# A change to a kernel

A Trainium2 kernel in raw Bass. Each change is traced through the code before it is run; then its result is given, and at the end why.

## The inputs

The reference program's inputs, by name, type and shape:

~~~text
r_user_idx: int32 [2048]
r_context_idx: int32 [2048, 3]
L0_rec_edge_index: int32 [2, 200000]
L0_rec_user_emb: float32 [12500, 64]
L0_rec_service_emb: float32 [12500, 64]
L0_rec_W1: float32 [64, 128]
L0_rec_att_src1: float32 [2, 64]
L0_rec_att_dst1: float32 [2, 64]
L0_rec_b1: float32 [128]
L0_rec_W2: float32 [128, 64]
L0_rec_att_src2: float32 [1, 64]
L0_rec_att_dst2: float32 [1, 64]
L0_rec_b2: float32 [64]
L0_rec_fc_w: float32 [256, 12500]
L0_rec_fc_b: float32 [12500]
~~~

## The kernel

This version passes the check below. Parts that the changes do not touch are left out, as marked.

~~~python
from contextlib import ExitStack, contextmanager
import numpy as np
import concourse.bass as bass
from concourse import mybir
F32 = mybir.dt.float32
F32R = mybir.dt.float32r
I32 = mybir.dt.int32
BF16 = mybir.dt.bfloat16
ALU = mybir.AluOpType
ACT = mybir.ActivationFunctionType
AX = mybir.AxisListType
P = 128
NODES = 12500
EDGES = 200000
D = 64
HEADS1, HEADS2 = 2, 1
BATCH = 2048
CTX = 3
SLOPE = 0.2
EPS = 1e-16
NEG = -1e30
NODE_BITS = 14
FIELD = (1 << NODE_BITS) - 1
NODE_AT = NODE_BITS + 1
TAG = 1 << (NODE_AT + NODE_BITS)
DUMMY = NODES << NODE_AT | TAG | 1
COLS = 2048
# ... lines 28 to 30 left out
IN_PARTS = 125
# ... lines 32 to 37 left out
ROWS = 64
GROUPS = 2 * (-(-(EDGES + NODES) // (P * ROWS * 2)))
TILES = GROUPS * ROWS
CHUNK = 4
CHUNKS = -(-(NODES + P) // (CHUNK * P))
ASKED = BATCH * CTX
WIDTH = CHUNKS * CHUNK * P
CHUNKS2 = -(-(ASKED + P) // (CHUNK * P))
WIDTH2 = CHUNKS2 * CHUNK * P
GRANULE = 4
ROWS2 = 32
PER_TILE = P // GRANULE
# ... lines 50 to 55 stand in the diff
LOADS = D + 1
ROW1 = LOADS + 2 * HEADS1
ROW2 = LOADS + 2 * HEADS2
class Mem:
    def __init__(self, nc, stack, stage):
        self.nc, self.stack, self.stage = nc, stack, stage
    def sbuf(self, name, shape, dtype=F32):
        return self.stack.enter_context(self.nc.sbuf_tensor(f"{self.stage}_{name}", shape, dtype))
    def psum(self, name, shape, dtype=F32):
        return self.stack.enter_context(self.nc.psum_tensor(f"{self.stage}_{name}", shape, dtype))
    def sem(self, name):
        return self.stack.enter_context(self.nc.semaphore(f"{self.stage}_{name}"))
class Steps:
    def __init__(self, eng, sem, base=0):
        self.eng, self.sem, self.base, self.n = eng, sem, base, 0
    def did(self, ins):
        ins.then_inc(self.sem, 1)
        self.n += 1
        return self.n
    def settle(self, n=None):
        self.eng.wait_ge(self.sem, self.base + (self.n if n is None else n))
    def then(self, ins):
        self.did(ins)
        self.settle()
def as_float(bits):
    return float(np.array(bits, np.int32).view(np.float32))
def weights_and_sort(nc, dram, keep):
    with ExitStack() as stack:
# ... lines 84 to 93 left out
        per = NODES // IN_PARTS
        table = m.sbuf("table", [IN_PARTS, per, ROW1])
        nodes = m.sbuf("nodes", [IN_PARTS, per, D])
# ... lines 97 to 105 left out
        turned = m.psum("turned", [P, COLS])
# ... lines 107 to 110 left out
        turned_nodes = [ps_w1t, ps_w2t]
# ... lines 112 to 128 left out
        ident = keep["ident"]
# ... lines 130 to 135 left out
        step = m.sem("step")
# ... lines 137 to 157 left out
        block = stack.enter_context(nc.Block())
        banks = COLS // BANK
        back_order = [b for h in range(banks // 2) for b in (banks // 2 + h, h)]
        def bank(b, size=BANK):
# ... lines 162 to 284 left out
            nc.tensor.matmul(ps_count[:, 1, 0:1], keep["before"][:, :], asked_until[:, P - 1:P], start=True, stop=True
                             ).then_inc(counted, 1)
# ... lines 287 to 317 left out
        def _(dve):
# ... lines 319 to 334 left out
                look.then(v.tensor_scalar(keep["before"][:, :], keep["lane"][:, :], part_float[:, 0:1], None,
                                          ALU.is_gt))
# ... lines 337 to 381 left out
            def exchange_then_turn(to, of, dist):
                for b in back_order:
                    a = pairs(of[:, bank(b)], dist)
                    compare(pairs(to[:, bank(b)], dist), a[LOW], a[HIGH], LOW, HIGH).then_inc(before_turn, 1)
# ... lines 386 to 392 left out
            def exchange_turned_back(to, n):
                for h in range(banks // 2):
                    dve.wait_ge(upper_ready, (n - 1) * (banks + banks // 2) + banks + h + 1)
                    dve.wait_ge(after_turn, (2 * n - 1) * banks + back_order.index(h) + 1)
# ... lines 397 to 400 left out
            for k in range(1, COL_BITS):
# ... lines 402 to 410 left out
                for j in reversed(range(k)):
# ... lines 412 to 420 left out
                    at, other = other, at
            for k in range(COL_BITS, COL_BITS + PART_BITS + 1):
                n = k - COL_BITS
                if n == 0:
                    mine.then(v.tensor_scalar(key_a[:, :], at[:, :], turn[:, 0:1], None, ALU.mult))
                    at = key_a
                else:
# ... lines 428 to 430 left out
                    of = turned
                    for j in reversed(range(n)):
                        to = key_b if (j % 2 == 0) else key_a
# ... lines 434 to 439 left out
                        of = to
                    if n == 1:
                        dve.sem_inc(before_turn, banks)
                    at = turned
                for j in reversed(range(COL_BITS)):
                    to = key_a if (at is not key_a) else key_b
                    if at is turned:
                        exchange_turned_back(to, n)
                    else:
                        exchange(to, at, 1 << j)
# ... lines 450 to 540 stand in the diff
        more = m.sbuf("more", [P, SHIFTS * GRANULE], I32)
        code = m.sbuf("code", [P, SHIFTS * GRANULE], I32)
        codes = m.sbuf("codes", [P, SHIFTS * GRANULE])
# ... lines 544 to 546 left out
        row = m.sbuf("row", [P, P])
# ... lines 548 to 550 left out
        loop = m.sbuf("loop", [P, P])
        first = m.sbuf("first", [P, 1])
        marks = m.sbuf("marks", [P, 3, P], BF16)
        turned = m.psum("turned", [P, 2, P])
        turned_first = m.psum("turned_first", [1, P])
        more_in = m.sem("more_in")
        step = m.sem("step")
        indexed = m.sem("indexed")
        turned_all = m.sem("turned_all")
        copied = m.sem("copied")
        marks_in = m.sem("marks_in")
        block = stack.enter_context(nc.Block())
        groups_in = P // ROWS2
        own = slice(GRANULE, GRANULE + P)
# ... lines 565 to 570 left out
        def _(sp):
            flat = dram["granules"].tensor
            for b in each_batch(sp):
                if b:
                    sp.wait_ge(copied, b)
                    sp.dma_start(more[:, :], bass.AP(tensor=flat, offset=b * P * P - GRANULE,
                                                     ap=[[P, P], [1, SHIFTS * GRANULE]])).then_inc(more_in, 16)
                sp.wait_ge(indexed, b + 1)
                for h in range(groups_in):
                    sp.dma_start(keep["marks2"][:, :, b * groups_in + h, :], marks[h * ROWS2:(h + 1) * ROWS2, :, :]
                                 ).then_inc(marks_in, 16)
                sp.wait_ge(marks_in, 16 * groups_in * (b + 1))
        @block.vector
        def _(dve):
            v = nc.vector
            mine = Steps(dve, step)
            for b in each_batch(dve):
                if b:
                    dve.wait_ge(more_in, 16 * b)
                    dve.wait_ge(marks_in, 16 * groups_in * b)
# ... lines 591 to 616 left out
                dve.sem_inc(indexed, 1)
                dve.wait_ge(turned_all, b + 1)
                tiles = slice(b * P, (b + 1) * P)
                mine.did(v.tensor_copy(keep["rows"][:, tiles], turned[:, 0, :]))
                mine.did(v.tensor_copy(keep["places"][:, tiles], turned[:, 1, :]))
                mine.then(v.tensor_copy(keep["window"][0:1, tiles], turned_first[:, :]))
                dve.sem_inc(copied, 1)
        @block.tensor
        def _(pe):
            for b in each_batch(pe):
                pe.wait_ge(indexed, b + 1)
                if b:
                    pe.wait_ge(copied, b)
                nc.tensor.transpose(turned[:, 0, :], row[:, :], keep["ident"][:, :])
                nc.tensor.transpose(turned[:, 1, :], place[:, :], keep["ident"][:, :])
                nc.tensor.transpose(turned_first[:, :], first[:, :], keep["ident"][:, :]).then_inc(turned_all, 1)
def clamp_indices(v, mine, idx, place, below):
    mine.then(v.tensor_copy(place[:, :], idx[:, :]))
# ... lines 635 to 641 stand in the diff
        x = scratch[:, n * COLS:(n + 1) * COLS]
        return x if dtype is F32 else x.bitcast(dtype)
    keys, low, edge, node = (wide(n, I32) for n in range(4))
    edges, nodes, asks, loops, others, state = (wide(n) for n in range(4, 10))
    until, need, own_row, row = wide(10), wide(11), wide(0), wide(4, I32)
    code, packed = wide(5, I32), wide(6, I32)
    room = scratch[:, 7 * COLS:12 * COLS].bitcast(BF16)
# ... lines 649 to 656 left out
    parts = m.sbuf("parts", [P, 4], BF16)
# ... lines 658 to 667 left out
    ps_parts = ps_choose[:, 8:8 + 4 * SHIFTS].rearrange("p (s c) -> p s c", c=4)
    ps_line = ps_choose[0:1, 256:256 + P]
    keys_in = m.sem("keys_in")
# ... lines 671 to 676 stand in the diff
    granules_out = m.sem("granules_out")
    counted = m.sem("counted")
    totals_ready = m.sem("totals_ready")
    onehots_ready = m.sem("onehots_ready")
    parts_ready = m.sem("parts_ready")
    bounds_ready = m.sem("bounds_ready")
    spread = m.sem("spread")
# ... lines 684 to 691 stand in the diff
        nc.gpsimd.iota(wanted[:, :], [[1, SHIFTS]], base=-1, channel_multiplier=PER_TILE,
                       allow_small_or_imprecise_dtypes=True).then_inc(consts, 1)
    def fetch(pool):
        pool.wait_ge(chosen_ready, 1)
        pool.wait_ge(granules_out, 16)
        for n in range(SHIFTS):
            nc.gpsimd.indirect_dma_start(
                keep["keys2"][:, n * GRANULE:(n + 1) * GRANULE], None, dram["granules"],
                bass.IndirectOffsetOnAxis(ap=keep["chosen"][:, n:n + 1], axis=0)).then_inc(chosen_in, 16)
        pool.wait_ge(chosen_in, 16 * SHIFTS)
    def tensor(pe):
        pe.wait_ge(scanned, 1)
        nc.tensor.matmul(ps_offset, keep["before"][:, :], until[:, COLS - 1:COLS], start=True, stop=True)
        nc.tensor.transpose(ps_line, state[:, COLS - 1:COLS], keep["ident"][:, :]).then_inc(turned, 1)
        pe.wait_ge(limited, 1)
        nc.tensor.matmul(ps_limit, line[0:1, 3, 0:P], keep["ones"][0:1, 0:1], start=True, stop=True).then_inc(turned, 1)
        pe.wait_ge(counted, 1)
        nc.tensor.matmul(ps_totals[:, 0:1], keep["before"][:, :], granules_until[:, per - 1:per], start=True, stop=True)
        nc.tensor.matmul(ps_totals[:, 1:2], keep["ones"][:, :], granules_until[:, per - 1:per], start=True, stop=True
                         ).then_inc(totals_ready, 1)
        pe.wait_ge(onehots_ready, 1)
        for n in range(SHIFTS):
            t = nc.tensor.matmul(ps_parts[:, n, :], above[:, n, :], parts[:, :], start=True, stop=True)
        t.then_inc(parts_ready, 1)
        for n in range(SHIFTS):
            if n >= SLOTS:
                pe.wait_ge(ranked, n - SLOTS + 1)
# ... lines 719 to 724 stand in the diff
            if n >= 2:
                act.wait_ge(ranked, n - 1)
            nc.scalar.activation(spare[:, n % 2, :], ps_free[n % SLOTS][:, :], ACT.Sign, bias=bounds[:, 0, n:n + 1], scale=-1.0,
                                 accum_out=counts[:, n:n + 1]).then_inc(ranked, 1)
    def vector(dve):
        v = nc.vector
        mine = Steps(dve, step)
        dve.wait_ge(keys_in, 16)
        mine.did(v.tensor_scalar(low, keys, (1 << NODE_AT) - 1, None, ALU.bitwise_and))
        mine.did(v.tensor_scalar(edge, keys, 1, FIELD, ALU.logical_shift_right, ALU.bitwise_and))
        mine.did(v.tensor_scalar(node, keys, NODE_AT, FIELD, ALU.logical_shift_right, ALU.bitwise_and))
        mine.settle()
        mine.did(v.tensor_scalar(asks, low, 0.0, None, ALU.is_equal))
# ... lines 738 to 749 stand in the diff
        mine.did(v.tensor_scalar(line[:, 1, 0:P], ps_line, 1.0, None, ALU.is_equal))
        mine.did(v.tensor_scalar(few[:, 0:1], ps_offset, 2.0, None, ALU.mult))
        mine.settle()
# ... lines 753 to 758 stand in the diff
        mine.did(v.tensor_copy(few[:, 1:2], ps_limit))
        mine.then(v.tensor_copy(row, own_row))
        mine.then(v.tensor_scalar(need, state, few[:, 1:2], few[:, 0:1], ALU.is_ge, ALU.add))
        mine.did(v.scalar_tensor_tensor(out=code, in0=until, scalar=2.0, in1=need, op0=ALU.mult, op1=ALU.add))
# ... lines 763 to 769 left out
        dve.sem_inc(packed_ready, 1)
        dve.sem_inc(counted, 1)
# ... lines 772 to 791 left out
        for n, to in enumerate((above, below)):
# ... lines 793 to 797 left out
        dve.sem_inc(onehots_ready, 1)
        dve.wait_ge(parts_ready, 1)
        mine.then(v.scalar_tensor_tensor(out=bounds[:, 1, :], in0=ps_parts[:, :, 0], scalar=64.0, in1=wanted[:, :],
                                         op0=ALU.mult, op1=ALU.subtract))
        mine.then(v.tensor_tensor(bounds[:, 1, :], ps_parts[:, :, 1], bounds[:, 1, :], ALU.add))
        mine.then(v.tensor_scalar(bounds[:, 0, :], bounds[:, 1, :], -1.0, 0.5 - centre, ALU.mult, ALU.add))
        dve.sem_inc(bounds_ready, 1)
        mine.did(v.tensor_copy(valid[:, :], ps_parts[:, :, 3]))
        mine.did(v.tensor_scalar(ids[:, :], ps_parts[:, :, 2], float(per), per / 2 - (GRANULES - 1), ALU.mult, ALU.add))
        mine.did(v.tensor_scalar(all_ids[:, :], wanted[:, :], 0.0, float(GRANULES), ALU.is_lt, ALU.mult))
# ... lines 808 to 814 stand in the diff
        mine.then(v.tensor_scalar(ids[:, :], ids[:, :], float(GRANULES - 1), few[:, 7:8], ALU.add, ALU.mult))
        mine.then(v.scalar_tensor_tensor(out=keep["chosen"][:, :], in0=all_ids[:, :], scalar=few[:, 5:6],
                                         in1=ids[:, :], op0=ALU.mult, op1=ALU.add))
        mine.then(v.scalar_tensor_tensor(out=few[:, 6:7], in0=few[:, 3:4], scalar=few[:, 7:8], in1=few[:, 5:6],
                                         op0=ALU.mult, op1=ALU.add))
        size_of = ROWS2 * PER_TILE
        mine.then(v.scalar_tensor_tensor(out=few_bits[:, 3:4], in0=few[:, 5:6], scalar=float(TILES * PER_TILE - 1),
                                         in1=few[:, 6:7], op0=ALU.mult, op1=ALU.add))
        mine.then(v.tensor_scalar(few_bits[:, 3:4], few_bits[:, 3:4], float(size_of - 1), None, ALU.add))
# ... lines 824 to 831 stand in the diff
@contextmanager
def only_if(eng, group, count):
    with eng.If(count > group):
# ... lines 835 to 848 stand in the diff
        both = 2 * heads
        width = LOADS + both
        fetched = m.sbuf("fetched", [P, 2 * rows, width])
        rows_now = m.sbuf("rows_now", [P, 2 * rows], I32)
        places_now = m.sbuf("places_now", [P, rows])
        weights_now = m.sbuf("weights_now", [P, heads, rows])
        onehot = m.sbuf("onehot", [P, SLOTS, heads, P])
        own_loop = m.sbuf("own_loop", [rows, heads, P])
        first = m.sbuf("first", [rows, P])
        last = m.sbuf("last", [rows, P])
# ... lines 859 to 869 left out
        weight = m.sbuf("weight", [rows, heads, P])
        old = m.sbuf("old", [1, heads])
        factor = m.sbuf("factor", [1, heads])
# ... lines 873 to 875 left out
        ps_sum = [m.psum(f"ps_sum{s}", [P, 512]) for s in range(SLOTS)]
        lane_close = ps_weights[:, 256:256 + P]
        turned_weights = ps_weights[:, 0:heads * rows].rearrange("p (h r) -> p h r", h=heads)
# ... lines 879 to 883 left out
        rows_copied = m.sem("rows_copied")
# ... lines 885 to 889 left out
        exponents_ready = m.sem("exponents_ready")
        weights_ready = m.sem("weights_ready")
        weights_turned = m.sem("weights_turned")
        weights_copied = m.sem("weights_copied")
        step = m.sem("step")
        lane_copied = m.sem("lane_copied")
        pe_passed = m.sem("pe_passed")
        pool_passed = m.sem("pool_passed")
# ... lines 898 to 904 stand in the diff
            if meanwhile:
# ... lines 906 to 915 stand in the diff
                            fetched[:, r, :], None, table,
                            bass.IndirectOffsetOnAxis(ap=rows_now[:, r:r + 1], axis=0)).then_inc(landed[half], 16)
            each_group(pool, 2, groups_most, always, count, two_groups)
            if meanwhile:
                meanwhile["fetch"](pool)
        if meanwhile:
            @block.sync
            def _(sp):
                meanwhile["sync"](sp)
        @block.tensor
        def _(pe):
            ident = keep["ident"]
            pe.sem_inc(summed, 2 * rows)
            if meanwhile:
                meanwhile["tensor"](pe)
            def two_groups(i):
                for half in range(2):
                    group = 2 * i + half
                    wait_alone(pe, landed[half], (i + 1) * (16 * rows), pe_passed)
# ... lines 935 to 938 left out
                    wait_alone(pe, tails_ready, group + 1, pe_passed)
# ... lines 940 to 944 left out
                    wait_alone(pe, carry_ready, group + 1, pe_passed)
                    nc.tensor.transpose(turned_carry[:, 0:both], carry[:, 0:rows], ident[0:both, 0:both])
                    nc.tensor.transpose(turned_carry[:, both:3 * heads], carry_back[:, 1:rows + 1],
                                        ident[0:heads, 0:heads]).then_inc(carry_turned, 1)
                    wait_alone(pe, weights_ready, group + 1, pe_passed)
                    for h in range(heads):
                        nc.tensor.transpose(turned_weights[:, h, :], weight[:, h, :], ident[0:rows, 0:rows])
                    nc.tensor.matmul(ps_factor, keep["ones"][0:1, 0:LOADS], factor[:, :], start=True, stop=True
                                     ).then_inc(weights_turned, 1)
                    for r in range(rows):
                        pe.wait_ge(onehot_ready, group * rows + (r + 1))
                        pe.wait_ge(added, group * rows + (r + 1))
                        nc.tensor.matmul(ps_sum[r % SLOTS][0:LOADS, 0:heads * P],
                                         fetched[:, half * rows + r, 0:LOADS],
                                         onehot[:, r % SLOTS].rearrange("p h c -> p (h c)"),
                                         start=True, stop=True).then_inc(summed, 1)
            each_group(pe, 2, groups_most, always, count, two_groups)
        @block.scalar
# ... lines 963 to 976 stand in the diff
            if meanwhile:
                meanwhile["vector"](dve)
            v.tensor_copy(lane_close, keep["lane"][:, :]).then_inc(lane_copied, 1)
# ... lines 980 to 986 stand in the diff
                mine = Steps(dve, step, group * steps)
                starts, ends = (marks[:, x, bass.ds(group, 1), :].rearrange("r o e -> r (o e)") for x in range(2))
                mine.did(v.tensor_tensor_scan(first[:, :], starts, starts, 0.0, ALU.min, ALU.min))
                mine.did(v.tensor_tensor_scan(last[:, ::-1], ends, ends, 0.0, ALU.min, ALU.min))
                dve.wait_ge(scores_turned, group + 1)
# ... lines 992 to 1011 left out
                dve.sem_inc(tails_ready, 1)
                dve.wait_ge(tails_turned, group + 1)
# ... lines 1014 to 1021 left out
                dve.sem_inc(carry_ready, 1)
                dve.wait_ge(carry_turned, group + 1)
# ... lines 1024 to 1049 left out
                dve.sem_inc(exponents_ready, 1)
                dve.wait_ge(weights_copied, group + 1)
                def add_run(q):
                    dve.wait_ge(summed, group * rows + (2 * rows + q + 1))
                    dve.wait_ge(added, group * rows + (SLOTS + q))
# ... lines 1055 to 1104 left out
        rows = m.sbuf("rows", [P, slots, CHUNK, ROW2])
# ... lines 1106 to 1111 left out
        pool_passed = m.sem("pool_passed")
# ... lines 1113 to 1118 left out
        rows_ready = m.sem("rows_ready")
        rows_copied = m.sem("rows_copied")
        ones_set = m.sem("ones_set")
        stored = [m.sem(f"stored{s}") for s in range(slots)]
        block = stack.enter_context(nc.Block())
        @block.gpsimd
        def _(pool):
            def step(i, k, j):
                if not (isinstance(i, int) and i < turn):
                    wait_alone(pool, divided, i - (turn - 1), pool_passed)
                for h in range(HEADS1):
                    pool.dma_start(inverse[h * D:(h + 1) * D, j, :],
                                   dram["inverses"][h:h + 1, bass.ds(i * size, size)].to_broadcast([D, size])
                                   ).then_inc(inverses_in[j], 16)
            pool.wait_ge(spread_out, 16)
            each_turn(pool, step)
# ... lines 1135 to 1184 left out
        def _(act):
            def copy_rows(i, k, j):
                slot = slot_of[j]
                act.wait_ge(rows_ready, i + 1)
                wait_past(act, stored[slot], 16 * chunks_in_slot_before(k, j))
                nc.scalar.copy(rows[:, slot, :, 0:D], ps_rows[slot][:, :, 0:D])
                nc.scalar.copy(rows[:, slot, :, LOADS:ROW2], ps_rows[slot][:, :, LOADS:ROW2]
                               ).then_inc(rows_copied, 1)
            def step(i, k, j):
                slot = slot_of[j]
                act.wait_ge(below_ready, i + 1)
                nc.scalar.activation(above[:, slot, :], mean[:, slot, :], ACT.Relu, bias=keep["b1"][:, 0:1])
                nc.scalar.activation(below[:, slot, :], below[:, slot, :], ACT.Exp).then_inc(parts_ready, 1)
                if not (isinstance(i, int) and i < 2):
                    copy_rows(i - 2, k - 1 if j < 2 else k, (j - 2) % turn)
            act.wait_ge(ones_set, 1)
            each_turn(act, step)
            copy_rows(CHUNKS - 2, turns - 1, turn - 2)
            copy_rows(CHUNKS - 1, turns - 1, turn - 1)
        @block.sync
        def _(sp):
            weights_row = acc[D:D + 1, :, :].rearrange("o h n -> o (h n)").rearrange("o (p c) -> o p c", p=P)
            sp.dma_start(spread[:, :], weights_row).then_inc(spread_in, 16)
            sp.wait_ge(inverted, 1)
            sp.dma_start(dram["inverses"].rearrange("h n -> (h n)").rearrange("(p c) -> p c", p=P), spread[:, :]
                         ).then_inc(spread_out, 16)
            table = dram["table2"].rearrange("(n b p) c -> p n b c", b=CHUNK, p=P)
            def step(i, k, j):
                sp.wait_ge(rows_copied, i + 1)
                sp.dma_start(table[:, bass.ds(i, 1)].rearrange("p o b c -> p (o b) c"), rows[:, slot_of[j], :, :]
                             ).then_inc(stored[slot_of[j]], 16)
            each_turn(sp, step)
            for s in range(slots):
                sp.wait_ge(stored[s], 16 * turns * slot_of.count(s))
# ... lines 1219 to 1224 left out
        rows = m.sbuf("rows", [P, slots, CHUNK, D])
        turned = [m.psum(f"turned{s}", [P, CHUNK, P]) for s in range(slots)]
# ... lines 1227 to 1230 left out
        rows_ready = m.sem("rows_ready")
        stored = [m.sem(f"stored{s}") for s in range(slots)]
        block = stack.enter_context(nc.Block())
        @block.tensor
        def _(pe):
            for i in range(CHUNKS2):
                if i >= slots:
                    pe.wait_ge(divided, i - slots + 1)
                for b in range(CHUNK):
                    at = (i * CHUNK + b) * P
                    t = nc.tensor.transpose(turned[i % slots][:, b, 0:LOADS], acc[:, 0, at:at + P],
                                            keep["ident"][0:LOADS, 0:LOADS])
                t.then_inc(part_turned, 1)
# ... lines 1244 to 1268 left out
        def _(sp):
            nodes = dram["nodes"].rearrange("(n b p) c -> p n b c", b=CHUNK, p=P)
            for i in range(CHUNKS2):
                sp.wait_ge(rows_ready, i + 1)
                sp.dma_start(nodes[:, i], rows[:, i % slots]).then_inc(stored[i % slots], 16)
            for s in range(slots):
                sp.wait_ge(stored[s], 16 * len(range(s, CHUNKS2, slots)))
def dense_layer(nc, dram, keep, out):
    with ExitStack() as stack:
        m = Mem(nc, stack, "dense")
        tiles = BATCH // P
        parts = CTX + 1
        deep = parts * D // P
        cols = 500
# ... lines 1283 to 1298 left out
        turned = [m.psum(f"turned{s}", [P, 2 * deep, P]) for s in range(2)]
# ... lines 1300 to 1304 left out
        step = m.sem("step")
# ... lines 1306 to 1315 left out
        block = stack.enter_context(nc.Block())
# ... lines 1317 to 1321 left out
        def _(sp):
            sp.dma_start(idx[:, :], dram["user_idx"].rearrange("(p t) -> p t", p=P)).then_inc(idx_in, 16)
            for s in range(pieces):
                sp.dma_start(raw[:, :, piece(s)], w_v[:, :, piece(s)]).then_inc(piece_in[s], 16)
            with sp.Fori(0, spans) as c:
                for t in range(tiles):
                    sp.wait_ge(biased, c * per_span + (t + 1) * pieces)
                    sp.dma_start(out_v[:, t, bass.ds(c * span, span)], results[:, t % ring, :]
                                 ).then_inc(stored[t % ring], 16)
            for s in range(ring):
                sp.wait_ge(stored[s], 16 * spans * tiles // ring)
# ... lines 1333 to 1405 left out
        def _(pool):
            pool.wait_ge(idx_ready, 1)
            for t in range(tiles):
                if t >= 2:
                    pool.wait_ge(x_turned, t - 1)
                for c in range(parts):
                    row = keep["ranks"][:, t * CTX + c - 1:t * CTX + c] if c else idx[:, t:t + 1]
                    nc.gpsimd.indirect_dma_start(
                        gathered[:, t % 2, c * D:(c + 1) * D], None, dram["nodes"] if c else dram["user"],
                        bass.IndirectOffsetOnAxis(ap=row, axis=0)).then_inc(landed[t % 2], 16)
        @block.tensor
        def _(pe):
            def turn_x(t):
                pe.wait_ge(landed[t % 2], 16 * parts * (t // 2 + 1))
# ... lines 1420 to 1425 left out
            def products(c, slot, first=False):
                if not first:
                    pe.wait_ge(w_split, (c + 1) * pieces)
                for t in range(tiles):
# ... lines 1430 to 1433 left out
                    for s in range(pieces):
# ... lines 1435 to 1438 left out
                        own = slice(t * P, (t + 1) * P)
# ... lines 1440 to 1461 left out
def declare(nc):
# ... lines 1463 to 1465 left out
    d = {"edges": a["L0_rec_edge_index"], "W1": a["L0_rec_W1"], "W2": a["L0_rec_W2"], "b1": a["L0_rec_b1"],
         "b2": a["L0_rec_b2"], "att_src1": a["L0_rec_att_src1"], "att_dst1": a["L0_rec_att_dst1"],
         "att_src2": a["L0_rec_att_src2"], "att_dst2": a["L0_rec_att_dst2"], "service": a["L0_rec_service_emb"],
# ... lines 1469 to 1476 stand in the diff
    return d
def program(nc, dram):
    with ExitStack() as stack:
        m = Mem(nc, stack, "all")
        keep = {
            "ident": m.sbuf("ident", [P, P]), "lane": m.sbuf("lane", [P, P]), "ones": m.sbuf("ones", [P, P]),
            "before": m.sbuf("before", [P, P]),
            "w1z": m.sbuf("w1z", [LOADS, HEADS1, P]),
            "w2ext": m.sbuf("w2ext", [P, ROW2]), "b1": m.sbuf("b1", [P, 1]), "b2": m.sbuf("b2", [P, D]),
            "ranks": m.sbuf("ranks", [P, ASKED // P], I32),
        }
        with ExitStack() as graph:
# ... lines 1489 to 1495 left out
                "keys2": m.sbuf("keys2", [P, SHIFTS * GRANULE], I32),
            }
            weights_and_sort(nc, dram, keep)
# ... lines 1499 to 1509 stand in the diff
            m = Mem(nc, graph, "graph2")
            keep["marks2"] = m.sbuf("marks2", [ROWS2, 3, GROUPS2, P], BF16)
            index_asked(nc, dram, keep)
            acc = m.sbuf("acc", [LOADS, HEADS2, WIDTH2])[:, :, :]
            sum_messages(nc, dram["table2"], keep, keep["marks2"], acc, HEADS2, "layer2", ROWS2, GROUPS2, P // ROWS2,
                         count=keep["asked_groups"][0:1, 0:1])
# ... lines 1516 to 1524 left out
~~~

## The check

Each version is built for the chip and then run in the instruction-level simulator with its race detector on. The run must end, and the outputs must be finite and agree with the reference within bounds. A version can fail by a data race, a semaphore race, a deadlock, NaN or inf, wrong values, a read of memory that it has not written, or a refusal by the build. The simulator fills memory that was never written with NaN and refuses most reads of bytes that still belong to an earlier tile.

## Change 1, to the kernel above

~~~diff
--- before.py
+++ after.py
@@ -50,6 +50,7 @@
 SHIFTS = PER_TILE + 2
 BATCHES2 = TILES // P
 GROUPS2 = TILES // ROWS2
+BLOCKS = TILES // P
 GRANULES = P * COLS // GRANULE
 REG_BATCH = 32
 SLOTS = 4
@@ -450,91 +451,90 @@
                     at = to
             assert at is key_a
             dve.sem_inc(sorted_keys, 1)
-def index_tiles(nc, dram, keep):
-    with ExitStack() as stack:
-        m = Mem(nc, stack, "index1")
-        keys = m.sbuf("keys", [ROWS, GROUPS, P + 2], I32)
-        node = m.sbuf("node", [ROWS, GROUPS, P + 2])
-        field = m.sbuf("field", [ROWS, GROUPS, P])
-        loop = m.sbuf("loop", [ROWS, GROUPS, P])
-        row = m.sbuf("row", [ROWS, GROUPS, P])
-        first = m.sbuf("first", [GROUPS, ROWS], I32)
-        turned = m.psum("turned", [P, 2, 2, ROWS])
-        turned_first = m.psum("turned_first", [GROUPS, ROWS])
-        keys_in = m.sem("keys_in")
-        step = m.sem("step")
-        rows_ready = m.sem("rows_ready")
-        turned_row = m.sem("turned_row")
-        copied = m.sem("copied")
-        nodes_ready = m.sem("nodes_ready")
-        turned_nodes = m.sem("turned_nodes")
-        first_ready = m.sem("first_ready")
-        window_out = m.sem("window_out")
-        window_in = m.sem("window_in")
-        block = stack.enter_context(nc.Block())
-        group = ROWS * P
-        @block.sync
-        def _(sp):
-            t = dram["keys"].tensor
-            for half in range(2):
-                n = GROUPS // 2
-                sp.dma_start(keys[:, half * n:(half + 1) * n],
-                             bass.AP(tensor=t, offset=half * n * group, ap=[[P, ROWS], [group, n], [1, P + 2]])
-                             ).then_inc(keys_in, 16)
-            sp.wait_ge(first_ready, 1)
-            sp.dma_start(dram["window"].rearrange("o (g r) -> (o g) r", g=GROUPS), first[:, :]).then_inc(window_out, 16)
-            sp.wait_ge(window_out, 16)
-            sp.dma_start(keep["window"][:, :], dram["window"]).then_inc(window_in, 16)
-            sp.wait_ge(window_in, 16)
-        @block.vector
-        def _(dve):
-            v = nc.vector
-            mine = Steps(dve, step)
-            starts, ends, others = (keep["marks"][:, x] for x in range(3))
-            dve.wait_ge(keys_in, 32)
-            mine.then(v.tensor_scalar(field[:, :, :].bitcast(I32), keys[:, :, 1:P + 1], 1, FIELD,
+def index_tiles(nc, dram, keep, m, scratch, ps_free, rows_now, rows_copied):
+    parts = [(0, 1), (1, BLOCKS)]
+    at = [6 * COLS]
+    def room(words):
+        at[0] += words
+        return scratch[:, at[0] - words:at[0]]
+    def tiles_of(x):
+        return x.rearrange("p (b e) -> p b e", b=BLOCKS)
+    keys = tiles_of(room(BLOCKS * (P + 2)).bitcast(I32))
+    node = tiles_of(room(BLOCKS * (P + 2)))
+    field, loop, row = (tiles_of(room(BLOCKS * P)) for _ in range(3))
+    marks = room(3 * BLOCKS * P // 2).bitcast(BF16).rearrange("p (x b e) -> p x b e", x=3, b=BLOCKS)
+    keys_in = [m.sem(f"keys_in{n}") for n in range(len(parts))]
+    step = m.sem("index_step")
+    rows_ready = m.sem("rows_ready")
+    rows_turned = m.sem("rows_turned")
+    rows_out = m.sem("rows_out")
+    places_out = m.sem("places_out")
+    marks_in = m.sem("marks_in")
+    def sync(sp):
+        t = dram["keys"].tensor
+        for n, (lo, hi) in enumerate(parts):
+            sp.dma_start(keys[:, lo:hi, :], bass.AP(tensor=t, offset=lo * P * P, ap=[[P, P], [P * P, hi - lo], [1, P + 2]])
+                         ).then_inc(keys_in[n], 16)
+    def sync_marks(sp):
+        sp.wait_ge(rows_ready, len(parts))
+        for half in range(2):
+            for x in range(3):
+                sp.dma_start(keep["marks"][:, x, half::2, :], marks[half * ROWS:(half + 1) * ROWS, x]
+                             ).then_inc(marks_in, 16)
+    def tensor(pe):
+        for n, (lo, hi) in enumerate(parts):
+            pe.wait_ge(rows_ready, n + 1)
+            for b in range(lo, hi):
+                if b >= 2:
+                    pe.wait_ge(rows_out, b - 1)
+                    pe.wait_ge(places_out, b - 1)
+                to = ps_free[b % 2]
+                nc.tensor.transpose(to[:, 0:P], row[:, b, :], keep["ident"][:, :])
+                nc.tensor.transpose(to[0:1, P:2 * P], node[:, b, 1:2], keep["ident"][:, :])
+                nc.tensor.transpose(ps_free[2 + b % 2][:, 0:P], loop[:, b, :], keep["ident"][:, :]).then_inc(rows_turned, 1)
+    def scalar(act):
+        for b in range(BLOCKS):
+            act.wait_ge(rows_turned, b + 1)
+            nc.scalar.copy(keep["places"][:, b * P:(b + 1) * P], ps_free[2 + b % 2][:, 0:P]).then_inc(places_out, 1)
+        act.wait_ge(places_out, BLOCKS)
+    def vector(dve):
+        v = nc.vector
+        mine = Steps(dve, step)
+        for n, (lo, hi) in enumerate(parts):
+            keys_now, node_now, field_now, loop_now, row_now = (x[:, lo:hi, :] for x in (keys, node, field, loop, row))
+            starts, ends, others = (marks[:, x, lo:hi, :] for x in range(3))
+            own = node_now[:, :, 1:P + 1]
+            dve.wait_ge(keys_in[n], 16)
+            mine.then(v.tensor_scalar(field_now.bitcast(I32), keys_now[:, :, 1:P + 1], 1, FIELD,
                                       ALU.logical_shift_right, ALU.bitwise_and))
-            mine.then(v.tensor_scalar(keys[:, :, :], keys[:, :, :], NODE_AT, FIELD,
-                                      ALU.logical_shift_right, ALU.bitwise_and))
-            mine.did(v.tensor_copy(node[:, :, :], keys[:, :, :]))
-            mine.then(v.tensor_copy(row[:, :, :], field[:, :, :].bitcast(I32)))
-            dve.sem_inc(nodes_ready, 1)
-            own = node[:, :, 1:P + 1]
-            mine.did(v.tensor_tensor(starts, own, node[:, :, 0:P], ALU.not_equal))
-            mine.did(v.tensor_tensor(ends[:, :, ::-1], own, node[:, :, 2:P + 2], ALU.not_equal))
-            mine.then(v.tensor_scalar(loop[:, :, :], row[:, :, :], 0.0, None, ALU.is_equal))
+            mine.then(v.tensor_scalar(keys_now, keys_now, NODE_AT, FIELD, ALU.logical_shift_right, ALU.bitwise_and))
+            mine.did(v.tensor_copy(node_now, keys_now))
+            mine.then(v.tensor_copy(row_now, field_now.bitcast(I32)))
+            mine.then(v.tensor_scalar(loop_now, row_now, 0.0, None, ALU.is_equal))
+            mine.did(v.tensor_scalar(others, loop_now, -NEG, NEG, ALU.mult, ALU.add))
+            mine.then(v.scalar_tensor_tensor(out=field_now, in0=own, scalar=1.0, in1=loop_now, op0=ALU.add, op1=ALU.mult))
+            mine.did(v.scalar_tensor_tensor(out=row_now, in0=row_now, scalar=-1.0, in1=field_now,
+                                            op0=ALU.add, op1=ALU.add))
+            mine.did(v.tensor_tensor(loop_now, own, node_now[:, :, 1:2].to_broadcast([P, hi - lo, P]), ALU.subtract))
+            mine.did(v.tensor_tensor(starts, own, node_now[:, :, 0:P], ALU.not_equal))
+            mine.did(v.tensor_tensor(ends[:, :, ::-1], own, node_now[:, :, 2:P + 2], ALU.not_equal))
+            mine.settle()
             mine.did(v.tensor_scalar(starts, starts, NEG, None, ALU.mult))
             mine.did(v.tensor_scalar(ends, ends, NEG, None, ALU.mult))
-            mine.did(v.tensor_scalar(others, loop[:, :, :], -NEG, NEG, ALU.mult, ALU.add))
-            mine.then(v.scalar_tensor_tensor(out=field[:, :, :], in0=own, scalar=1.0, in1=loop[:, :, :],
-                                             op0=ALU.add, op1=ALU.mult))
-            mine.did(v.scalar_tensor_tensor(out=row[:, :, :], in0=row[:, :, :], scalar=-1.0, in1=field[:, :, :],
-                                            op0=ALU.add, op1=ALU.add))
-            mine.did(v.tensor_tensor(loop[:, :, :], own, node[:, :, 1:2].to_broadcast([ROWS, GROUPS, P]), ALU.subtract))
             mine.settle()
             dve.sem_inc(rows_ready, 1)
-            dve.wait_ge(turned_nodes, 1)
-            v.tensor_copy(first[:, :], turned_first[:, :]).then_inc(first_ready, 1)
-            for pair in range(GROUPS // 2):
-                dve.wait_ge(turned_row, pair + 1)
-                to = slice(2 * pair * ROWS, 2 * (pair + 1) * ROWS)
-                v.tensor_copy(keep["rows"][:, to].rearrange("p (b r) -> p b r", b=2), turned[:, 0])
-                v.tensor_copy(keep["places"][:, to].rearrange("p (b r) -> p b r", b=2),
-                              turned[:, 1]).then_inc(copied, 1)
-        @block.tensor
-        def _(pe):
-            pe.wait_ge(nodes_ready, 1)
-            nc.tensor.transpose(turned_first[:, :], node[:, :, 1], keep["ident"][0:ROWS, 0:ROWS]
-                                ).then_inc(turned_nodes, 1)
-            pe.wait_ge(rows_ready, 1)
-            for pair in range(GROUPS // 2):
-                if pair:
-                    pe.wait_ge(copied, pair)
-                for what, of in enumerate((row, loop)):
-                    for b in range(2):
-                        last = nc.tensor.transpose(turned[:, what, b], of[:, 2 * pair + b, :],
-                                                   keep["ident"][0:ROWS, 0:ROWS])
-                last.then_inc(turned_row, 1)
+            for b in range(lo, hi):
+                dve.wait_ge(rows_turned, b + 1)
+                of, cols = ps_free[b % 2], slice(b * P, (b + 1) * P)
+                if b == 0:
+                    v.tensor_copy(rows_now[:, :], of[:, 0:P]).then_inc(rows_copied, 2)
+                else:
+                    v.tensor_copy(keep["rows"][:, cols], of[:, 0:P])
+                v.tensor_copy(keep["window"][0:1, cols], of[0:1, P:2 * P]).then_inc(rows_out, 1)
+        dve.wait_ge(rows_out, BLOCKS)
+    def marked(eng):
+        eng.wait_ge(marks_in, 16 * 6)
+    return {"sync": sync, "sync_marks": sync_marks, "tensor": tensor, "scalar": scalar, "vector": vector, "marked": marked}
 def index_asked(nc, dram, keep):
     with ExitStack() as stack:
         m = Mem(nc, stack, "index2")
@@ -635,7 +635,7 @@
     mine.then(v.tensor_scalar(below[:, :], place[:, :], 0.0, float(NODES), ALU.is_lt, ALU.mult))
     mine.then(v.tensor_tensor(place[:, :], place[:, :], below[:, :], ALU.add))
     mine.then(v.tensor_scalar(place[:, :], place[:, :], 0.0, float(NODES - 1), ALU.max, ALU.min))
-def choose_granules(nc, dram, keep, m, scratch, ps_free):
+def choose_granules(nc, dram, keep, m, scratch, ps_free, marked, clear):
     per = COLS // GRANULE
     centre = per // 2
     def wide(n, dtype=F32):
@@ -671,6 +671,8 @@
     step = m.sem("choose_step")
     consts = m.sem("consts")
     scanned = m.sem("scanned")
+    fields_ready = m.sem("fields_ready")
+    converted = m.sem("converted")
     turned = m.sem("turned")
     limited = m.sem("limited")
     packed_ready = m.sem("packed_ready")
@@ -684,8 +686,9 @@
     ranked = m.sem("ranked")
     chosen_ready = m.sem("chosen_ready")
     chosen_in = m.sem("chosen_in")
-    def sync(sp):
+    def sync_keys(sp):
         sp.dma_start(keys, dram["keys"][1:1 + P * COLS].rearrange("(p c) -> p c", p=P)).then_inc(keys_in, 16)
+    def sync_packed(sp):
         sp.wait_ge(packed_ready, 1)
         sp.dma_start(dram["granules"].rearrange("(p g) e -> p (g e)", p=P), packed).then_inc(granules_out, 16)
     def gpsimd(pool):
@@ -719,6 +722,9 @@
             nc.tensor.matmul(ps_free[n % SLOTS][:, :], above[:, n, :], centred[:, :], start=True, stop=True
                              ).then_inc(spread, 1)
     def scalar(act):
+        act.wait_ge(fields_ready, 1)
+        nc.scalar.copy(nodes, node).then_inc(converted, 1)
+        nc.scalar.copy(edges, edge).then_inc(converted, 1)
         act.wait_ge(bounds_ready, 1)
         for n in range(SHIFTS):
             act.wait_ge(spread, n + 1)
@@ -738,12 +744,12 @@
         mine.did(v.tensor_scalar(loops, low, 1.0, None, ALU.is_le))
         mine.did(v.tensor_scalar(others, low, 1.0, None, ALU.is_gt))
         mine.settle()
+        dve.sem_inc(fields_ready, 1)
+        marked(dve)
         mine.did(v.tensor_tensor_scan(state, others, asks, 0.5, ALU.mult, ALU.add))
         mine.did(v.tensor_tensor_scan(until, asks, asks, 0.0, ALU.add, ALU.max))
         mine.settle()
         dve.sem_inc(scanned, 1)
-        mine.did(v.tensor_copy(nodes, node))
-        mine.did(v.tensor_copy(edges, edge))
         mine.did(v.memset(line[:, 2, :], 0.0))
         dve.wait_ge(turned, 1)
         mine.did(v.tensor_scalar(line[:, 0, 0:P], ps_line, 0.5, None, ALU.is_equal))
@@ -753,6 +759,7 @@
         mine.then(v.tensor_tensor_scan(line[:, 2, 1:P + 1], line[:, 0, 0:P], line[:, 1, 0:P], 0.0, ALU.mult, ALU.add))
         mine.then(v.tensor_scalar(line[:, 3, 0:P], line[:, 2, 0:P], -0.5, 1.0, ALU.mult, ALU.add))
         dve.sem_inc(limited, 1)
+        dve.wait_ge(converted, 2)
         mine.then(v.scalar_tensor_tensor(out=own_row, in0=nodes, scalar=1.0, in1=loops, op0=ALU.add, op1=ALU.mult))
         mine.then(v.scalar_tensor_tensor(out=own_row, in0=edges, scalar=-1.0, in1=own_row, op0=ALU.add, op1=ALU.add))
         dve.wait_ge(turned, 2)
@@ -808,7 +815,12 @@
         mine.did(v.tensor_scalar(few[:, 7:8], few[:, 5:6], -1.0, 1.0, ALU.mult, ALU.add))
         mine.settle()
         mine.did(v.tensor_tensor(all_ids[:, :], all_ids[:, :], wanted[:, :], ALU.add))
+        dve.wait_ge(granules_out, 16)
+        last = 7 * COLS + SHIFTS * P
+        clear(dve, 0, 7 * COLS)
+        clear(dve, last, HEADS1 * WIDTH)
         dve.wait_ge(ranked, SHIFTS)
+        clear(dve, 7 * COLS, last)
         mine.then(v.scalar_tensor_tensor(out=ids[:, :], in0=counts[:, :], scalar=0.5, in1=ids[:, :],
                                          op0=ALU.mult, op1=ALU.add))
         mine.then(v.tensor_tensor(ids[:, :], ids[:, :], valid[:, :], ALU.mult))
@@ -824,8 +836,8 @@
         mine.then(v.tensor_scalar(keep["asked_groups"][:, :], few_bits[0:1, 3:4], size_of.bit_length() - 1, None,
                                   ALU.arith_shift_right))
         dve.sem_inc(chosen_ready, 1)
-        dve.wait_ge(granules_out, 16)
-    return {"sync": sync, "gpsimd": gpsimd, "fetch": fetch, "tensor": tensor, "scalar": scalar, "vector": vector}
+    return {"sync_keys": sync_keys, "sync_packed": sync_packed, "gpsimd": gpsimd, "fetch": fetch, "tensor": tensor,
+            "scalar": scalar, "vector": vector}
 def wait_alone(eng, sem, value, passed):
     eng.wait_ge(sem, value)
     eng.sem_inc(passed, 1)
@@ -835,14 +847,20 @@
         yield
     with eng.Else():
         eng.nop()
-def each_group(eng, per, most, always, count, body):
-    with eng.Fori(0, always // per) as i:
-        body(i)
+def each_group(eng, per, most, always, count, body, apart=False):
+    def run(first, end):
+        if apart and end == most:
+            with eng.Fori(first // per, end // per - 1) as i:
+                body(i)
+            body(end // per - 1, last=True)
+        else:
+            with eng.Fori(first // per, end // per) as i:
+                body(i)
+    run(0, always)
     if always < most:
         groups = eng.value_load(count, min_val=1, max_val=most)
         with only_if(eng, always, groups):
-            with eng.Fori(always // per, most // per) as i:
-                body(i)
+            run(always, most)
 def sum_messages(nc, table, keep, marks, acc, heads, stage, rows, groups_most, always, count=None, meanwhile=None):
     with ExitStack() as stack:
         m = Mem(nc, stack, stage)
@@ -898,7 +916,7 @@
         onehot_ready = m.sem("onehot_ready")
         summed = m.sem("summed")
         added = m.sem("added")
-        meanwhile = meanwhile(m, ps_sum) if meanwhile else {}
+        meanwhile = meanwhile(m, ps_sum, rows_now, rows_copied, added) if meanwhile else {}
         block = stack.enter_context(nc.Block())
         @block.gpsimd
         def _(pool):
@@ -906,10 +924,7 @@
                 meanwhile["gpsimd"](pool)
             def two_groups(i):
                 for half in range(2):
-                    pool.wait_ge(summed, (2 * i + half + 1) * rows)
-                    nc.gpsimd.tensor_copy(rows_now[:, half * rows:(half + 1) * rows],
-                                          keep["rows"][:, bass.ds((2 * i + half) * rows, rows)]
-                                          ).then_inc(rows_copied, 1)
+                    wait_alone(pool, summed, (2 * i + half + 1) * rows, pool_passed)
                     wait_alone(pool, rows_copied, 2 * i + half + 1, pool_passed)
                     for r in range(half * rows, (half + 1) * rows):
                         nc.gpsimd.indirect_dma_start(
@@ -963,14 +978,21 @@
         def _(act):
             if meanwhile:
                 meanwhile["scalar"](act)
-            def one_group(group):
-                act.wait_ge(exponents_ready, group + 1)
-                nc.scalar.activation(factor[:, :], old[:, :], ACT.Exp)
-                nc.scalar.activation(weight[:, :, :], z[:, :, :], ACT.Exp).then_inc(weights_ready, 1)
-                nc.scalar.copy(places_now[:, :], keep["places"][:, bass.ds(group * rows, rows)])
-                act.wait_ge(weights_turned, group + 1)
-                nc.scalar.copy(weights_now[:, :, :], turned_weights).then_inc(weights_copied, 1)
-            each_group(act, 1, groups_most, always, count, one_group)
+            else:
+                nc.scalar.copy(rows_now[:, :], keep["rows"][:, 0:2 * rows]).then_inc(rows_copied, 2)
+            def two_groups(i, last=False):
+                for half in range(2):
+                    group = 2 * i + half
+                    act.wait_ge(exponents_ready, group + 1)
+                    nc.scalar.activation(factor[:, :], old[:, :], ACT.Exp)
+                    nc.scalar.activation(weight[:, :, :], z[:, :, :], ACT.Exp).then_inc(weights_ready, 1)
+                    nc.scalar.copy(places_now[:, :], keep["places"][:, bass.ds(group * rows, rows)])
+                    if not last:
+                        nc.scalar.copy(rows_now[:, half * rows:(half + 1) * rows],
+                                       keep["rows"][:, bass.ds((group + 2) * rows, rows)]).then_inc(rows_copied, 1)
+                    act.wait_ge(weights_turned, group + 1)
+                    nc.scalar.copy(weights_now[:, :, :], turned_weights).then_inc(weights_copied, 1)
+            each_group(act, 2, groups_most, always, count, two_groups, apart=True)
         @block.vector
         def _(dve):
             v = nc.vector
@@ -980,7 +1002,8 @@
             dve.wait_ge(lane_copied, 1)
             v.memset(carry[:, :], NEG)
             v.memset(carry_back[:, :], NEG)
-            v.memset(acc, 0.0).then_inc(added, SLOTS)
+            if not meanwhile:
+                v.memset(acc, 0.0).then_inc(added, SLOTS)
             dve.wait_ge(added, SLOTS)
             steps = 24 + 6 * heads
             def one_group(group):
@@ -1469,8 +1492,7 @@
          "user": a["L0_rec_user_emb"], "fc_w": a["L0_rec_fc_w"], "fc_b": a["L0_rec_fc_b"],
          "user_idx": a["r_user_idx"], "ctx_idx": a["r_context_idx"]}
     d["out"] = nc.dram_tensor("out", [BATCH, NODES], F32, kind="ExternalOutput").ap()
-    for name, shape, dt in (("keys", [1 + P * COLS], I32), ("window", [1, TILES], I32),
-                            ("granules", [GRANULES, GRANULE], I32), ("rank_of", [P * P, 1], I32),
+    for name, shape, dt in (("keys", [1 + P * COLS], I32), ("granules", [GRANULES, GRANULE], I32), ("rank_of", [P * P, 1], I32),
                             ("table1", [LOOP_PARTS * P, ROW1], F32),
                             ("inverses", [HEADS1, WIDTH], F32), ("table2", [WIDTH, ROW2], F32), ("nodes", [WIDTH2, D], F32)):
         d[name] = nc.dram_tensor(name, shape, dt, kind="Internal").ap()
@@ -1499,11 +1521,30 @@
             with ExitStack() as one:
                 m = Mem(nc, one, "graph1")
                 keep["marks"] = m.sbuf("marks", [ROWS, 3, GROUPS, P], BF16)
-                index_tiles(nc, dram, keep)
                 whole = m.sbuf("acc", [P, HEADS1, WIDTH])
                 acc = whole[0:LOADS, :, :]
-                def meanwhile(inner, ps_free):
-                    return choose_granules(nc, dram, keep, inner, whole[:, :, :].rearrange("p h n -> p (h n)"), ps_free)
+                def meanwhile(inner, ps_free, rows_now, rows_copied, added):
+                    scratch = whole[:, :, :].rearrange("p h n -> p (h n)")
+                    def clear(dve, lo, hi):
+                        nc.vector.memset(scratch[0:LOADS, lo:hi], 0.0).then_inc(added, 2 if lo == 0 else 1)
+                    index = index_tiles(nc, dram, keep, inner, scratch, ps_free, rows_now, rows_copied)
+                    choose = choose_granules(nc, dram, keep, inner, scratch, ps_free, index["marked"], clear)
+                    def sync(sp):
+                        index["sync"](sp)
+                        choose["sync_keys"](sp)
+                        index["sync_marks"](sp)
+                        choose["sync_packed"](sp)
+                    def tensor(pe):
+                        index["tensor"](pe)
+                        choose["tensor"](pe)
+                    def scalar(act):
+                        index["scalar"](act)
+                        choose["scalar"](act)
+                    def vector(dve):
+                        index["vector"](dve)
+                        choose["vector"](dve)
+                    return {"sync": sync, "gpsimd": choose["gpsimd"], "fetch": choose["fetch"], "tensor": tensor,
+                            "scalar": scalar, "vector": vector}
                 sum_messages(nc, dram["table1"], keep, keep["marks"], acc, HEADS1, "layer1", ROWS, GROUPS, GROUPS,
                              meanwhile=meanwhile)
                 update_nodes(nc, dram, keep, acc)
~~~

### Trace

1. The hunks in order.
 - Constant `BLOCKS = TILES // P`.
 - `index_tiles` becomes part functions. It works in `scratch` from column 6*COLS, uses the PSUM banks `ps_free[0..3]`, and has new semaphores keys_in0/1, rows_ready, rows_turned, rows_out, places_out, marks_in.
 - `choose_granules`: sync is split, ACT does `nodes` and `edges` (fields_ready, converted), `marked(dve)` is added, and three `clear` calls increment `added`.
 - `each_group` gets `apart`.
 - `sum_messages`: the Pool copy of `rows_now` goes, ACT does it instead, and the `acc` memset is conditional.
 - The DRAM `window` goes.
 - `program` glues the parts together.

2. Sizes. GROUPS = 2*13 = 26, TILES = 1664, BLOCKS = 13, WIDTH = 25*512 = 12800, so `scratch` has 25600 words. The rooms start at 12288: keys to 13978, node to 15668, field to 17332, loop to 18996, row to 20660, marks (3*13*128/2 = 2496) to 23156. All lie inside 25600. The largest key read is 12*16384 + 127*128 + 129 = 212993, below 262145.

3. Layout. `keys[p,b,e]` is key b*16384 + p*128 + e, so partition p of block b is tile b*128+p. The transpose of `row[:, b, :]` gives columns b*P.. of `keep["rows"]`, the right tile order. Block b holds groups 2b and 2b+1, and `keep["marks"][:, x, half::2, :]` receives 13 groups from 64 partitions, shape [64,13,128] on both sides. The reversal of `ends` is kept.

4. Vector order in index. `field_now` is settled before keys is overwritten in place. `node_now` and `row_now` are settled before `loop_now`. `others` reads loop, and the following `then` settles it before loop is rewritten. `starts` and `ends` are settled before scaling, and again before `sem_inc(rows_ready)`. The intermediate values all have a wait, which the Trainium skill demands for same-engine reads on VectorE.

5. Banks. b=0 uses banks 0 and 2, b=1 uses 1 and 3, b=2 waits rows_out >= 1 and places_out >= 1, and b=12 waits 11 and 11. Each reader waits rows_turned >= b+1. Is the first copy of a pair, without an increment, finished when the window copy increments rows_out? The skill calls VectorE's queue strict FIFO, so the second copy finishes behind the first; the pair shares its order with the reader's bank. This closes.

6. Can the spread matmuls of choose (n=2, bank 2) meet ACT's last place copy? PE itself waited only for places_out 11. ACT runs `wait_ge(places_out, BLOCKS)` before its converts, DVE waits `converted` 2 before `own_row` and sends onehots_ready later, and PE waits for that. Ordered. Banks 0 and 1 are covered by `dve.wait_ge(rows_out, BLOCKS)`.

7. Overlap of index rooms with choose. `asks` (12288 to 14336), `loops` (to 16384) and `others` (to 18432) are written before `marked`. They cover keys, node, field and part of loop. DVE passed rows_turned 13, which follows the third transpose of every block, so PE is done reading. The marks begin at 20660. `state` (18432 to 20480), `until` (20480 to 22528) and `need` come after `marked`, which waits 96 = 16*6. The keys DMA of choose fills 0 to 2048 and touches nothing of index.

8. ACT converts. node and edge are settled before fields_ready. The targets are wide 5 and 4 (8192 to 12288), clear of the index rooms. DVE rewrites them as `row` and `code` only after `converted` 2. Values fit 14 bits, exact in fp32.

9. Clears. The first covers 0 to 14336 after granules_out 16, so the DMA from `packed` has ended. The second covers 18688 (14336 + 34*128) to 25600, before `ranked`. Could PE or ACT still use something there? PE reads `above` and `centred`, and ACT writes `spare`. `above` and `below` in bf16 would take 2*34*128/2 = 4352 words, exactly the gap kept until `ranked`. The lines placing `above`, `below`, `centred` and `spare` are left out; nothing printed puts them past 18688. The third clear waits for all SHIFTS activations, hence for all spread matmuls. The increments are 2+1+1 = 4 = SLOTS, and DVE waits `added` 4 before any run is added.

10. Can PE pass `added` >= 1 early? Its group 0 also needs tails_ready and carry_ready, which DVE sends only after it has waited for `added` 4. Closed.

11. `rows_now`. In layer 1 DVE writes 128 columns and adds 2. ACT writes the half for group+2 after exponents_ready of group+1, which rests on scores from `landed[half]`; so the gathers using that half's offsets are complete. ACT adds 2 per pair for i = 0..11: 2+24 = 26, and Pool's last wait is 26. The last body skips the copy, since columns for groups 26 and 27 do not exist. `keep["rows"]` block 0 is never written in layer 1, but ACT reads only from group 2, column 128 on. Can the two producers of rows_copied be confused? DVE's increment precedes ACT's causally: ACT's first needs group 0 landed, which needs DVE's.

12. Layer 2: GROUPS2 = 52, always = 4. ACT copies 64 columns and adds 2. `run(0,4)` has end 4, not 52, so it is a plain loop reaching group 5's columns (up to 192 of 1664), written by index_asked. `run(4,52)` loops 2..24, then body(25, last). The total is 2+50 = 52, matching Pool. If only four groups run, the extra copies are followed on ACT by weights_copied, for which DVE waits.

13. `fetched` WAR: Pool still waits `summed` (g+1)*64 against an initial 128, so group g-2 is finished. `keep["window"]` is written by DVE and waited through rows_out. `keep["places"]` is written and read by ACT after places_out 13. In layer 1 ACT reads `keep["rows"]` only after an exponents_ready sent by DVE far later.

14. Progress: SP sends both key loads and choose's keys, then waits rows_ready 2, then sends marks. DVE part 0 needs only block 0, PE b=0 and b=1 need no drain, and b=2 needs rows_out 1, already given. Pool's groups 0 and 1 start early and group 2 waits for PE. No cycle appears. All new operands are DVE, ACT or PE on legal memories; Pool touches no PSUM.

15. Weighing: no fault follows from the printed lines. The riskiest new access is `clear(dve, last, HEADS1 * WIDTH)` before `ranked`, supported by the exact 4352-word gap but resting on unprinted placements. For the wide overlaps, `marked` and rows_turned 13 close the question. The forecast is a pass, with a race as the residual risk.

Verdict before the run: it passes the check (chance of passing: 80 in 100).

### Result

The version passed the check. It also gave the right result on a Trainium2 chip.

## Why change 1 passed

A near version failed with a data race:

~~~text
PsumBankConflict: PSUM bank conflict (core 0): DVE READ(layer1_ps_sum0) and the earlier Activation READ(layer1_ps_sum0) both use PSUM bank 3, partitions 0-31, and nothing orders them: the earlier instruction is Activation instruction #63 and engine DVE is only synchronized with Activation instructions through #62.
Prior Instruction I-3136 : ACT TensorCopy wait:S[layer1_rows_turned]>=1 out=[dt.float32@graph_places_set:[[1664, 128], [1, 128]]] in=[dt.float32@layer1_ps_sum0_set+128:[[512, 128], [1, 128]]]  update:S[layer1_places_out]++1
[cut]
~~~

From that version to this one:

~~~diff
--- before.py
+++ after.py
@@ -486,15 +486,15 @@
             pe.wait_ge(rows_ready, n + 1)
             for b in range(lo, hi):
-                if b >= SLOTS:
-                    pe.wait_ge(rows_out, b - SLOTS + 1)
-                    pe.wait_ge(places_out, b - SLOTS + 1)
-                to = ps_free[b % SLOTS]
+                if b >= 2:
+                    pe.wait_ge(rows_out, b - 1)
+                    pe.wait_ge(places_out, b - 1)
+                to = ps_free[b % 2]
                 nc.tensor.transpose(to[:, 0:P], row[:, b, :], keep["ident"][:, :])
-                nc.tensor.transpose(to[:, P:2 * P], loop[:, b, :], keep["ident"][:, :])
-                nc.tensor.transpose(to[0:1, 2 * P:3 * P], node[:, b, 1:2], keep["ident"][:, :]).then_inc(rows_turned, 1)
+                nc.tensor.transpose(to[0:1, P:2 * P], node[:, b, 1:2], keep["ident"][:, :])
+                nc.tensor.transpose(ps_free[2 + b % 2][:, 0:P], loop[:, b, :], keep["ident"][:, :]).then_inc(rows_turned, 1)
     def scalar(act):
         for b in range(BLOCKS):
             act.wait_ge(rows_turned, b + 1)
-            nc.scalar.copy(keep["places"][:, b * P:(b + 1) * P], ps_free[b % SLOTS][:, P:2 * P]).then_inc(places_out, 1)
+            nc.scalar.copy(keep["places"][:, b * P:(b + 1) * P], ps_free[2 + b % 2][:, 0:P]).then_inc(places_out, 1)
         act.wait_ge(places_out, BLOCKS)
     def vector(dve):
@@ -526,10 +526,10 @@
             for b in range(lo, hi):
                 dve.wait_ge(rows_turned, b + 1)
-                of, cols = ps_free[b % SLOTS], slice(b * P, (b + 1) * P)
+                of, cols = ps_free[b % 2], slice(b * P, (b + 1) * P)
                 if b == 0:
                     v.tensor_copy(rows_now[:, :], of[:, 0:P]).then_inc(rows_copied, 2)
                 else:
                     v.tensor_copy(keep["rows"][:, cols], of[:, 0:P])
-                v.tensor_copy(keep["window"][0:1, cols], of[0:1, 2 * P:3 * P]).then_inc(rows_out, 1)
+                v.tensor_copy(keep["window"][0:1, cols], of[0:1, P:2 * P]).then_inc(rows_out, 1)
         dve.wait_ge(rows_out, BLOCKS)
     def marked(eng):
~~~

The easiest place to break is where DVE and ACT both drain the transposes. `rows_turned` reaching b+1 releases both engines at once, and nothing orders one against the other.

In this version DVE reads `ps_free[b % 2]`, banks 0 and 1 of the four. ACT reads `ps_free[2 + b % 2]`, banks 2 and 3. The two never share a bank, even when one lags.

The near version put both transposes in `ps_free[b % SLOTS]`. Its message shows ACT copying places from `layer1_ps_sum0_set+128` after `rows_turned>=1`, while a DVE read uses the same bank 3, partitions 0-31, unordered. At b=0 those are ACT's `[:, P:2 * P]` and DVE's `of[:, 0:P]` or the one-row window read; the DVE instruction is not printed.

The deciding rule comes from the message and from the Trainium skill's PSUM page: two engines in one bank and quadrant collide, reads against reads and disjoint columns included. The near version on a chip: not run.

Reuse is closed too. Block b returns to the banks of b-2, and PE first waits for `rows_out` and `places_out` to reach b-1. Afterwards `act.wait_ge(places_out, BLOCKS)` and `dve.wait_ge(rows_out, BLOCKS)` precede choose's use of the banks.

The trace in hindsight. The forecast was right. Step 5 decided it: banks 0/2 and 1/3, and waits of 11 at b=12, all recount correctly. It tested only PE rewrites against readers and never said that DVE and ACT are released together and must read different banks, which is the near version's fault.

Step 12's "written by index_asked" rests on the omitted `each_batch`: batch 0 writes columns 0 to 127, while the early copies reach 191. Layer 1's blocks 1 to 12 had already written 128 to 1663.

Step 9 guessed the placement of `above`, `below`, `centred` and `spare`; its 4352 and 18688 recount. The pass settles the doubt about that early clear for the simulator's race check, and the right chip result agrees.

To carry over. When one semaphore releases two engines to drain PSUM, check that they read different banks or quadrants, even if both only read and their columns are disjoint.
